# Score pipeline of the cross-attention loop rotated to run two steps ahead, with setup work moved between engines

A Trainium2 kernel in raw Bass, reviewed for correctness before it was run.

## The reference

~~~python
import numpy as np
import jax
import jax.numpy as jnp
def _softmax(x, axis=-1):
    return jax.nn.softmax(x, axis=axis)
def _gelu(x):
    return jax.nn.gelu(x, approximate=True)
def _silu(x):
    return jax.nn.silu(x)
def _sigmoid(x):
    return jax.nn.sigmoid(x)
def _layernorm(x, axis=-1, eps=1e-05):
    m = jnp.mean(x, axis=axis, keepdims=True)
    v = jnp.var(x, axis=axis, keepdims=True)
    return (x - m) / jnp.sqrt(v + eps)
def _scatter_add(tgt, idx, src, axis=0):
    return tgt.at[idx].add(src)
def _segment_sum(src, seg, n):
    return jax.ops.segment_sum(src, seg, n)
kernel_name = 'mk_xattn_ffn_d1_seqx_r8_439370'
def setup_inputs(seed: int=0):
    np.random.seed(seed)
    _w = jnp.asarray
    def _rec_inputs():
        import jax
        import jax.numpy as jnp
        _rk = jax.random.key(seed)
        x = -0.0002928 + 1 * jax.random.normal(jax.random.fold_in(_rk, 1), (1, 1024, 128), jnp.float32)
        _lenS = 1024 - jax.random.randint(jax.random.fold_in(_rk, 7), (1,), 0, max(1, 1024 // 4) + 1, jnp.int32)
        _lenS2 = 6404 - jax.random.randint(jax.random.fold_in(_rk, 8), (1,), 0, max(1, 6404 // 4) + 1, jnp.int32)
        _ctx_1024P = jax.random.normal(jax.random.fold_in(_rk, 11), (1, 16, 128), jnp.float32)
        _ctx_1024c = jax.random.dirichlet(jax.random.fold_in(_rk, 511), 0.3 * jnp.ones((16,), jnp.float32), (1, 6404))
        _ctx_1024t = jnp.einsum('bsk,bkd->bsd', _ctx_1024c, _ctx_1024P)
        _ctx_1024t = _ctx_1024t * jax.lax.rsqrt(jnp.mean(jnp.square(_ctx_1024t)) + 1e-12) * 0.953939
        ctx_1024 = -1.39393e-06 + 0.999914 * (_ctx_1024t + 0.3 * jax.random.normal(jax.random.fold_in(_rk, 611), (1, 6404, 128), jnp.float32))
        _validS = jnp.arange(1024)[None, :] < _lenS[:, None]
        _validS2 = jnp.arange(6404)[None, :] < _lenS2[:, None]
        _causal = jnp.tril(jnp.ones((1024, 1024), dtype=bool))
        mask_BxSxS2_bk1 = jnp.broadcast_to(_validS2[:, None, :], (1, 1024, 6404))
        return (x, ctx_1024, mask_BxSxS2_bk1)
    x, ctx_1024, mask_BxSxS2_bk1 = _rec_inputs()
    def _L0_xattn_setup():
        import jax, jax.numpy as jnp
        import numpy as np
        B, S, D, H = (2, 256, 128, 16)
        HD = D // H
        def _split_heads(x):
            b, s, _ = x.shape
            return x.reshape(b, s, H, HD).transpose(0, 2, 1, 3)
        key = jax.random.key(seed)
        ks = jax.random.split(key, 12)
        scale = 1.0 / np.sqrt(D)
        inp = {'query': jax.random.normal(ks[0], (B, S, D), jnp.float32), 'key': jax.random.normal(ks[1], (B, S, D), jnp.float32), 'value': jax.random.normal(ks[2], (B, S, D), jnp.float32), 'mask': jnp.broadcast_to(jnp.triu(jnp.ones((S, S), jnp.bool_), k=1), (B, S, S)), 'Wq': jax.random.normal(ks[3], (D, D), jnp.float32) * scale, 'bq': jnp.zeros((D,), jnp.float32), 'Wk': jax.random.normal(ks[4], (D, D), jnp.float32) * scale, 'bk': jnp.zeros((D,), jnp.float32), 'Wv': jax.random.normal(ks[5], (D, D), jnp.float32) * scale, 'bv': jnp.zeros((D,), jnp.float32), 'Wo': jax.random.normal(ks[6], (D, D), jnp.float32) * scale, 'bo': jnp.zeros((D,), jnp.float32)}
        return inp
    _L0_xattn_all = _L0_xattn_setup()
    _L0_xattn_in = {k: v for k, v in _L0_xattn_all.items() if k in ('Wq', 'bq', 'Wk', 'bk', 'Wv', 'bv', 'Wo', 'bo')}
    del _L0_xattn_all
    def _L0_ffn_setup():
        import jax, jax.numpy as jnp
        import numpy as np
        NUM_EXPERTS = 8
        TOP_K = 2
        key = jax.random.key(seed)
        ks = jax.random.split(key, 6)
        B, S, D, F = (2, 256, 128, 512)
        E = NUM_EXPERTS
        sd = 1.0 / np.sqrt(D)
        sf = 1.0 / np.sqrt(F)
        return {'x': jax.random.normal(ks[0], (B, S, D), dtype=jnp.float32), 'gate_w': jax.random.normal(ks[1], (E, D), dtype=jnp.float32) * sd, 'w1': jax.random.uniform(ks[2], (F, E, D), dtype=jnp.float32, minval=-sd, maxval=sd), 'b1': jax.random.uniform(ks[3], (E, F), dtype=jnp.float32, minval=-sd, maxval=sd), 'w2': jax.random.uniform(ks[4], (D, E, F), dtype=jnp.float32, minval=-sf, maxval=sf), 'b2': jax.random.uniform(ks[5], (E, D), dtype=jnp.float32, minval=-sf, maxval=sf)}
    _L0_ffn_all = _L0_ffn_setup()
    _L0_ffn_in = {k: v for k, v in _L0_ffn_all.items() if k in ('gate_w', 'w1', 'b1', 'w2', 'b2')}
    del _L0_ffn_all
    return {'x': x, 'ctx_1024': ctx_1024, 'mask_BxSxS2_bk1': mask_BxSxS2_bk1, 'L0_xattn_Wq': _L0_xattn_in['Wq'], 'L0_xattn_bq': _L0_xattn_in['bq'], 'L0_xattn_Wk': _L0_xattn_in['Wk'], 'L0_xattn_bk': _L0_xattn_in['bk'], 'L0_xattn_Wv': _L0_xattn_in['Wv'], 'L0_xattn_bv': _L0_xattn_in['bv'], 'L0_xattn_Wo': _L0_xattn_in['Wo'], 'L0_xattn_bo': _L0_xattn_in['bo'], 'L0_ffn_gate_w': _L0_ffn_in['gate_w'], 'L0_ffn_w1': _L0_ffn_in['w1'], 'L0_ffn_b1': _L0_ffn_in['b1'], 'L0_ffn_w2': _L0_ffn_in['w2'], 'L0_ffn_b2': _L0_ffn_in['b2']}
def reference(x, ctx_1024, mask_BxSxS2_bk1, L0_xattn_Wq, L0_xattn_bq, L0_xattn_Wk, L0_xattn_bk, L0_xattn_Wv, L0_xattn_bv, L0_xattn_Wo, L0_xattn_bo, L0_ffn_gate_w, L0_ffn_w1, L0_ffn_b1, L0_ffn_w2, L0_ffn_b2):
    import jax
    import jax.numpy as jnp
    def _L0_xattn_ref(query, key, value, mask, Wq, bq, Wk, bk, Wv, bv, Wo, bo):
        import jax, jax.numpy as jnp
        import numpy as np
        B, S, D, H = (2, 256, 128, 16)
        HD = D // H
        def _split_heads(x):
            b, s, _ = x.shape
            return x.reshape(b, s, H, HD).transpose(0, 2, 1, 3)
        q = _split_heads(query @ Wq.T + bq)
        k = _split_heads(key @ Wk.T + bk)
        v = _split_heads(value @ Wv.T + bv)
        scores = jnp.einsum('bhqd,bhkd->bhqk', q, k) / jnp.sqrt(jnp.float32(HD))
        scores = jnp.where(mask[:, None, :, :], jnp.finfo(scores.dtype).min, scores)
        attn = jax.nn.softmax(scores, axis=-1)
        ctx = jnp.einsum('bhqk,bhkd->bhqd', attn, v)
        merged = ctx.transpose(0, 2, 1, 3).reshape(query.shape[0], -1, D)
        out = merged @ Wo.T + bo
        return out
    def _L0_ffn_ref(x, gate_w, w1, b1, w2, b2):
        import jax, jax.numpy as jnp
        import numpy as np
        NUM_EXPERTS = 8
        TOP_K = 2
        logits = jnp.einsum('bsd,ed->bse', x, gate_w)
        probs = jax.nn.softmax(logits, axis=-1)
        topk_probs, topk_idx = jax.lax.top_k(probs, TOP_K)
        oh = jax.nn.one_hot(topk_idx, NUM_EXPERTS, dtype=x.dtype)
        h = jnp.einsum('bsd,fed,bske->bskf', x, w1, oh)
        h = h + jnp.take(b1, topk_idx, axis=0)
        h = jax.nn.gelu(h)
        y = jnp.einsum('bskf,def,bske->bskd', h, w2, oh)
        y = y + jnp.take(b2, topk_idx, axis=0)
        out = jnp.sum(y * topk_probs[..., None], axis=-2)
        return out
    x = x + _L0_xattn_ref(_layernorm(x, axis=-1), ctx_1024, ctx_1024, mask_BxSxS2_bk1, L0_xattn_Wq, L0_xattn_bq, L0_xattn_Wk, L0_xattn_bk, L0_xattn_Wv, L0_xattn_bv, L0_xattn_Wo, L0_xattn_bo)
    x = x + _L0_ffn_ref(_layernorm(x, axis=-1), L0_ffn_gate_w, L0_ffn_w1, L0_ffn_b1, L0_ffn_w2, L0_ffn_b2)
    return x
_drawn_inputs = setup_inputs
def setup_inputs(seed=0):
    import zlib
    import numpy as np
    out = dict(_drawn_inputs(seed))
    spreads = {'L0_xattn_bq': (0.0, 0.355),
     'L0_xattn_bk': (0.0, 0.8),
     'L0_xattn_bv': (0.0, 0.1),
     'L0_xattn_bo': (0.0, 0.1)}
    factors = {'L0_ffn_b1': 7.297, 'L0_ffn_b2': 5.16}
    for name, (base, spread) in spreads.items():
        noise = np.random.default_rng([zlib.crc32(name.encode()), seed]).standard_normal(out[name].shape)
        drawn = base * np.exp(spread * noise) if base else spread * noise
        out[name] = jnp.asarray(drawn.astype(out[name].dtype))
    for name, factor in factors.items():
        out[name] = (out[name] * factor).astype(out[name].dtype)
    return out
~~~

## The kernel before

This version passed the check below.

Parts that the change does not touch are left out, as marked.

~~~python
import concourse.bass as bass
from concourse import mybir
from contextlib import ExitStack
F32 = mybir.dt.float32
BF16 = mybir.dt.bfloat16
U8 = mybir.dt.uint8
U16 = mybir.dt.uint16
I32 = mybir.dt.int32
U32 = mybir.dt.uint32
ACT = mybir.ActivationFunctionType
ALU = mybir.AluOpType
AX = mybir.AxisListType
P = 128
S, D, H = 1024, 128, 16
HD = D // H
S2 = 6404
E, F = 8, 512
QT = S // P
FT = F // P
T = -(-S2 // P)
PAD = T * P - S2
KW = T * P
SCALE = float(HD) ** -0.5
BIG = 2.0 ** 100
EPS = 1e-5
MASK_CUTS = [(0, 36), (36, T)]
MASK_ROWS = [(0, 2)] + [(t, t + 1) for t in range(2, QT)]
GATE_STEPS = 13
XE = E + 1
PAIRS = 2 * S
NT = (PAIRS - E) // P + E
ROW = D + 2
XS_CUTS = [(0, 2), (2, 8), (8, 16), (16, NT)]
WST = 1032
COMBOS = [(0, 0), (1, 0), (2, 0), (0, 1), (1, 1), (0, 2), (1, 2)]
Q_RUNS = [(0, 3, 0), (3, 2, 1), (5, 2, 2)]
KEY_RUNS = [(8, 3), (32, 2), (48, 2)]
KEY_DMAS = 2 * len(KEY_RUNS)
G = H // 2
CHUNKS = -(-T // 4)
BF16_ONES = 1.0 + 0x3F80 / 2.0 ** 23
BOUND = 40.0
CTX_CUTS = [(4, 12), (12, 24), (24, 36), (36, T)]
ALL = 255.0 * P
def build(nc, x, ctx_in, mask, Wq, bq, Wk, bk, Wv, bv, Wo, bo, gate_w, w1, b1, w2, b2, out):
    with ExitStack() as es:
        def sb(name, shape, dt):
            return es.enter_context(nc.sbuf_tensor(name, shape, dt))
        def sem(name):
            return es.enter_context(nc.semaphore(name))
        kparts_dram = nc.dram_tensor("kparts_dram", (3, P, P), BF16, kind="Internal").ap()
        qparts_dram = nc.dram_tensor("qparts_dram", (len(COMBOS), P, S), BF16, kind="Internal").ap()
        xs_dram = nc.dram_tensor("xs_dram", (NT * P, ROW), F32, kind="Internal").ap()
        ys_dram = nc.dram_tensor("ys_dram", (PAIRS + 3 * P, D), F32, kind="Internal").ap()
# ... lines 55 to 149 left out
        back = [arenaA[:, 2080:3104], after[:, 4096:5120]]
        lgx = after[:, 1800:1800 + QT * XE].rearrange("p (t e) -> p t e", e=XE)
        soft = after[:, 1872:1872 + QT * XE].rearrange("p (t e) -> p t e", e=XE)
        ln = after[:, 1944:1944 + 6 * QT].rearrange("p (a t) -> p a t", a=6)
        squared = after[:, 2048:3072].rearrange("p (t d) -> p t d", d=D)
        ctxq = after[:, 3072:4096].rearrange("p (t d) -> p t d", d=D)
        ctxqT = after[:, 4096:5120]
        g = after[:, 5120:5888].rearrange("p (a b) -> p a b", a=12)
        epi_e = after[0:E, 3072:4096]
        nmax = early[:, 2736:2784].rearrange("p (a h) -> p a h", a=3)
        csums = early[:, 2720:2720 + CHUNKS]
        q_squares = arenaA[:, 3584:4096].bitcast(BF16).rearrange("p (b k) -> p b k", b=2)
        rowkey = arenaB[:, 1:4, :].rearrange("p a b -> p (a b)")
        pick = w1flat[:, 2560:4096].bitcast(BF16)
        bits = [w1flat[:, 0:64 * 36].bitcast(BF16), early[:, 3136:4096].bitcast(BF16)]
        squares = early[:, 2176:2688].bitcast(BF16).rearrange("p (b k) -> p b k", b=2)
        xs_sb = masks_f32[:, 0:NT * ROW].rearrange("p (j c) -> p j c", c=ROW)
        hT = masks_f32[:, 3000:4024].rearrange("p (b t q) -> p b t q", b=2, t=FT)
        tail = arenaB[:, :, :].rearrange("p a b -> p (a b)")
        before_b = tail[:, 0:64].bitcast(BF16)
        ones_b = tail[:, 64:128].bitcast(BF16)
        steps_j = tail[:, 128:192].rearrange("p (e j) -> p e j", j=QT)
        below = tail[:, 192:256].rearrange("p (e f) -> p e f", f=E)
        wst = tail[:, 256:256 + 3 * WST].rearrange("p (b c) -> p b c", b=3)
        xsT = tail[:, 3352:3608].rearrange("p (b q) -> p b q", b=2)
# ... lines 175 to 190 left out
        bank = es.enter_context(nc.psum_tensor("bank", [P, 8, 512], F32))
# ... lines 192 to 209 left out
        def _(sp):
# ... lines 211 to 239 left out
            for c, reps, part in Q_RUNS:
                sp.dma_start(qparts_dram[c:c + reps].rearrange("c p q -> p c q"),
                             qparts[:, part:part + 1, :].broadcast_to([P, reps, S])).then_inc(s["qw"], 16)
            sp.wait_ge(s["qw"], 16 * len(Q_RUNS))
            for half in range(2):
                for w in range(2):
# ... lines 246 to 273 left out
            with sp.Fori(1, n + 1) as i:
                key_rows(i, 1, s["kch"], s["kw"], s["kr"], s["kc"])
            sp.wait_ge(s["mb"], partial + 1)
            sp.sem_inc(s["sp_at"], 1)
            sp.dma_start(w1raw, w1.rearrange("(a p) e d -> p a e d", p=P)).then_inc(s["w1_in"], 16)
            sp.dma_start(w2raw, w2).then_inc(s["w2_in"], 16)
            sp.wait_ge(s["fill"], 2)
            for b in range(3):
                sp.dma_start(xs_dram.rearrange("(j s) c -> s j c", s=P)[:, b:NT:3, :],
                             fill[:, b:b + 1, :].broadcast_to([P, len(range(b, NT, 3)), ROW])).then_inc(s["xs_fill"], 16)
            sp.wait_ge(s["scat"], 16 * 2 * QT)
            for k, (j0, j1) in enumerate(XS_CUTS):
                sp.dma_start(xs_sb[:, j0:j1, :], xs_dram.rearrange("(j s) c -> s j c", s=P)[:, j0:j1, :]).then_inc(xs_in[k], 16)
            for b in range(3):
                sp.wait_ge(y_out[b], 16 * len(range(b, NT, 3)))
            sp.dma_start(back[0].rearrange("p (t d) -> p t d", d=D), ys_dram[0:S, :].rearrange("(p t) d -> p t d", t=QT)).then_inc(s["acc0"], 16)
            sp.dma_start(back[1].rearrange("p (t d) -> p t d", d=D), ys_dram[S:2 * S, :].rearrange("(p t) d -> p t d", t=QT)).then_inc(s["acc1"], 16)
# ... lines 291 to 294 left out
        def _(pool):
# ... lines 296 to 302 left out
            pool.dma_start(ctx_sb[PAD // 4:P, 0:4, :].rearrange("p j d -> p (j d)"),
                           ctx_in[0, 0:4 * P - PAD, :].rearrange("(p j) d -> p (j d)", j=4)).then_inc(s["ctx_in"], 16)
            nc.gpsimd.memset(ones[:, :], 1.0).then_inc(s["const"], 1)
            nc.gpsimd.memset(gateT[:, E:XE], -1.0 / D).then_inc(s["gxr"], 1)
            pool.wait_ge(s["const"], 3)
# ... lines 308 to 321 left out
            pool.dma_start(b2_sb[:, :], b2).then_inc(s["b2_in"], 16)
            pool.dma_start(bo_all, bo.rearrange("(a n) -> a n", a=1).broadcast_to([P, D])).then_inc(s["b2_in"], 16)
            nc.gpsimd.memset(mask_u8[:, :, 0:PAD], 1).then_inc(s["pad"], 1)
            nc.gpsimd.memset(onesb[:, :], 1.0).then_inc(s["const"], 1)
# ... lines 326 to 328 left out
            pool.wait_ge(s["ln"], 5)
            nc.gpsimd.memset(rowkey, -1.0).then_inc(s["rowkey"], 1)
            pool.wait_ge(s["rowkey"], 1)
            sources = rowkey.rearrange("p (c g w r) -> p c g w r", c=3, g=G, w=2)
            for j, (part, _) in enumerate(COMBOS):
                nc.gpsimd.iota(sources[:, part, :, :, 8 + HD * j:8 + HD * (j + 1)], [[2, G], [1, 2], [H, HD]], base=0, channel_multiplier=0,
                               allow_small_or_imprecise_dtypes=True).then_inc(s["rowkey"], 1)
            nc.gpsimd.memset(shift_rows[:, :], 0.0).then_inc(s["rowkey"], 1)
            pool.wait_ge(s["rowkey"], len(COMBOS) + 2)
            for w in range(2):
                nc.gpsimd.memset(shift_rows[64 * w:64 * w + 1, :], 1.0).then_inc(s["rowkey"], 1)
            for w in range(2):
                nc.gpsimd.memset(qS[64 * w:64 * w + 8, :, :].bitcast(F32), BF16_ONES).then_inc(s["qzero"], 1)
            for w in range(2):
                nc.gpsimd.memset(keys_in[64 * w:64 * w + 8, :, :].bitcast(F32), 0.0).then_inc(s["kzero"], 1)
                pool.wait_ge(s["kzero"], w + 1)
            nc.gpsimd.memset(vcur[:, :, :], 0.0).then_inc(s["vzero"], 1)
            pool.wait_ge(s["vzero"], 1)
            nc.gpsimd.memset(vcur[:, :, HD:HD + 1], 1.0).then_inc(s["vinit"], 1)
            pool.wait_ge(s["q_sb"], 2)
            nc.gpsimd.tensor_copy(qparts[:, 1, :], qres).then_inc(s["q_sb"], 1)
            pool.wait_ge(s["plan_ready"], 1)
            nc.gpsimd.memset(s2row[:, :], float(S2)).then_inc(s["s2"], 1)
            pool.wait_ge(s["bias"], 1)
            nc.gpsimd.tensor_copy(keys_in[0:1, :, :].rearrange("p g k -> p (g k)"), shift_col[0:1, :].broadcast_to([1, G * P])).then_inc(s["bias"], 1)
            n = pool.value_load(plan[0:1, 64:65], min_val=1, max_val=T)
            def tile_in(place, cb, projected, before, values=False):
                tile = pool.value_load(place, min_val=0, max_val=T - 1)
                pool.wait_ge(projected, before)
                if values:
                    pool.wait_ge(s["vn"], before)
                    nc.gpsimd.tensor_copy(keep[:, :], flags[:, 0, bass.ds(tile, 1)]).then_inc(s["kp"], 1)
                    pool.wait_ge(s["kp"], 2 * before + 1)
                    nc.gpsimd.tensor_tensor(bvk[:, :], bv_all[:, :], keep[:, :].broadcast_to([P, D]), ALU.mult).then_inc(s["kp"], 1)
                nc.gpsimd.tensor_copy(cT[:, :], ctx_sb[:, bass.ds(tile, 1), :].rearrange("p a d -> p (a d)")).then_inc(cb, 1)
                return tile
# ... lines 365 to 369 left out
            with pool.If(general):
                pool.wait_ge(s["kv"], 1)
                pool.wait_ge(s["mt"], 2)
                with pool.Fori(0, n) as i:
                    mask_tile(i, tile_in(plan[0:1, bass.ds(i, 1)], s["m_cb"], s["m_kv"], i + 1))
# ... lines 375 to 390 left out
            nc.gpsimd.tensor_tensor(gx[:, :, 0:E], x_gate.rearrange("p (t e) -> p t e", e=E),
                                    stat[:, 4, :].rearrange("p (t a) -> p t a", a=1).broadcast_to([P, QT, E]), ALU.mult).then_inc(s["gxr"], 1)
            nc.gpsimd.tensor_scalar(gx[:, :, E:XE], stat[:, 0, :].rearrange("p (t a) -> p t a", a=1), -1.0 / D, None, ALU.mult).then_inc(s["gxr"], 1)
            pool.wait_ge(s["gxr"], 3)
            nc.gpsimd.tensor_tensor(gx[:, :, :], gx[:, :, :], bo_x.rearrange("p (a e) -> p a e", a=1).broadcast_to([P, QT, XE]), ALU.add).then_inc(s["gxr"], 1)
            nc.gpsimd.tensor_tensor(x_sb[:, :, :], x_sb[:, :, :], bo_all.rearrange("p (a d) -> p a d", a=1).broadcast_to([P, QT, D]), ALU.add).then_inc(s["gxr"], 1)
            pool.wait_ge(s["u_ps"], 2)
            nc.gpsimd.memset(before_b[:, :], 1.0).then_inc(s["tconst"], 1)
# ... lines 399 to 405 left out
            nc.gpsimd.iota(steps_j[:, :, :], [[0, E], [P, QT]], base=0, channel_multiplier=0,
                           allow_small_or_imprecise_dtypes=True).then_inc(s["tconst"], 1)
            pool.wait_ge(s["ac"], n * 8 + 2)
            pool.sem_inc(s["pool_at"], 1)
            nc.gpsimd.iota(tile_idx[:, :, :], [[1, 24], [0, E]], base=0, channel_multiplier=0,
# ... lines 411 to 456 left out
        def _(dve):
# ... lines 458 to 463 left out
            def ors(b, t0, t1):
                c0, c1 = MASK_CUTS[b]
                words = slice(c0 * P // 4, c1 * P // 4)
                for t in range(t0, t1):
                    dve.wait_ge(mask_in[b][t], 16)
                    if t > 1:
                        dve.wait_ge(s["and_"], at["and"])
                    nc.vector.scalar_tensor_tensor(and_acc[:, words], maskw[:, 0, words] if t == 1 else and_acc[:, words], 1, maskw[:, t, words],
                                                   ALU.logical_shift_left, ALU.bitwise_or).then_inc(s["and_"], 1)
                    at["and"] += 1
            def numbers(b):
                c0, c1 = MASK_CUTS[b]
                dve.wait_ge(s["and_"], at["and"])
                nc.vector.tensor_copy(bits[b], and_acc[:, :].bitcast(U8)[:, c0 * P:c1 * P]).then_inc(s["acb"], 1)
            def key_flags(b):
# ... lines 479 to 486 left out
            ors(0, 1, 2)
            dve.wait_ge(s["rowkey"], len(COMBOS) + 4)
            nc.vector.tensor_scalar(pick, rowkey, iota_p[:, :], None, ALU.is_equal).then_inc(s["pick"], 1)
            ors(0, 2, 4)
            dve.wait_ge(s["qk_sb"], 1)
# ... lines 492 to 497 left out
            numbers(0)
            dve.wait_ge(s["qn_ps"], 1)
            nc.vector.tensor_reduce(nmax[:, 0, :], bank[:, 2, 0:P].rearrange("p (t h) -> p h t", h=H), axis=AX.X, op=ALU.max).then_inc(s["bd"], 1)
            nc.vector.tensor_copy(bv_all[:, :], bank[:, 2, P:2 * P]).then_inc(s["kb_sb"], 1)
# ... lines 502 to 518 left out
            dve.wait_ge(s["pl_sb"], 12)
            nc.vector.scalar_tensor_tensor(hot[0:T, :], iota_s[0:T, :], tprod[0:T, 3:4], tcol[0:T, 0:1].broadcast_to([T, 64]), ALU.is_equal, ALU.mult).then_inc(s["pl_sb"], 1)
            dve.wait_ge(s["kn_ps"], CHUNKS)
            nc.vector.tensor_reduce(nmax[:, 2, :], sizes[:, 32:T, :].rearrange("p t h -> p h t"), axis=AX.X, op=ALU.max).then_inc(s["bd"], 1)
            dve.wait_ge(s["pl_ps"], 3)
            nc.vector.tensor_scalar(plan[0:1, 64:65], pb[0:1, 8:9], 1.0, None, ALU.max)
            nc.vector.tensor_copy(plan[0:1, 0:64], pb[0:1, 64:128]).then_inc(s["plan_ready"], 1)
            dve.wait_ge(s["plan_ready"], 1)
            tile0 = dve.value_load(plan[0:1, 0:1], min_val=0, max_val=T - 1)
# ... lines 528 to 572 left out
            dve.wait_ge(s["pl_sb"], 15)
            nc.vector.scalar_tensor_tensor(plan[0:1, 66:67], bound[:, 6:7], bound[:, 5:6], bound[:, 4:5], ALU.mult, ALU.add).then_inc(s["gen_ready"], 1)
            dve.wait_ge(s["mt"], 2)
            nc.vector.tensor_copy(maskT[:, 0, :], maskT_ps).then_inc(s["mc"], 1)
# ... lines 577 to 667 left out
            with dve.If(n - partial):
                with dve.Fori(partial, n) as i:
                    tile_sums(i, False)
            dve.wait_ge(s["ac"], n * 8 + 2)
            dve.sem_inc(s["dve_at"], 1)
            for hf in range(2):
                dve.wait_ge(s["u_ps"], hf + 1)
                U = bank[:, 4 * hf:4 * hf + 4, :].rearrange("p t (k c) -> p (t k) c", c=32)
# ... lines 676 to 685 left out
                nc.vector.tensor_tensor(tmp.rearrange("p (t h) c -> p t h c", h=H), flag.rearrange("p (t h a) -> p t h a", h=H, a=1).broadcast_to([P, 4, H, HD]),
                                        vsumB[:, :].rearrange("p (a h c) -> p a h c", a=1, c=HD).broadcast_to([P, 4, H, HD]), ALU.mult).then_inc(s["u_dve"], 1)
                dve.wait_ge(s["u_dve"], c0 + 3)
                nc.vector.tensor_tensor(cq, tmp, U[:, :, 0:HD], ALU.add)
# ... lines 690 to 775 left out
            dve.wait_ge(s["tile_tab"], 1)
            nc.vector.tensor_tensor(tile_cmp, tiles_upto[0:1, :].rearrange("p (a e) -> p a e", a=1).broadcast_to([1, 24, E]), tile_idx, ALU.is_le).then_inc(s["tile_tab"], 1)
            dve.wait_ge(s["tile_tab"], 2)
            nc.vector.tensor_reduce(tile_e, tile_cmp, axis=AX.X, op=ALU.add).then_inc(s["tile_tab"], 1)
# ... lines 780 to 820 left out
        def _(act):
            nc.scalar.preload_act_table(ACT.Sqrt)
            act.wait_ge(s["gate_in"], 16)
            nc.scalar.activation(gate_c, gate_raw, ACT.Copy, scale=-1.0 / D, accum_out=gate_mid[:, :]).then_inc(s["gmid"], 1)
            act.wait_ge(s["gmid"], 1)
            nc.scalar.activation(gate_c, gate_raw, ACT.Identity, bias=gate_mid[:, :]).then_inc(s["gmid"], 1)
            act.wait_ge(s["row_in"], 64)
            for row, flat in ((0, bq_turned), (1, bk_turned)):
                nc.scalar.activation(flat[:, :].rearrange("p (d h) -> p h d", h=H), brow[0:1, row, :].rearrange("p (h d) -> p h d", d=HD), ACT.Copy).then_inc(s["qk_rows"], 1)
            act.wait_ge(s["wt_ps"], 1)
            nc.scalar.activation(wT[:, 0:4, :], bank[:, 4, :].rearrange("p (a b) -> p a b", a=4), ACT.Copy).then_inc(s["wt_sb"], 1)
            act.wait_ge(s["wt_sb"], 1)
            for which, turn in ((1, wk_turned), (0, wq_turned)):
                nc.scalar.activation(turn[:, :].rearrange("p (d h) -> p h d", h=H), wT[:, which, :].rearrange("p (h d) -> p h d", d=HD), ACT.Copy).then_inc(s["wk_sb"], 1)
            act.wait_ge(s["qk_ps"], 1)
            nc.scalar.activation(qk_col[:, :], bank[:, 6, 0:3], ACT.Copy).then_inc(s["qk_sb"], 1)
            act.wait_ge(s["wt_ps"], 2)
            nc.scalar.activation(gateT[:, 0:E], bank[:, 5, 0:E], ACT.Copy).then_inc(s["wt_sb"], 1)
            act.wait_ge(s["ln"], 5)
            nc.scalar.activation(stat[:, 2, :], stat[:, 1, :], ACT.Sqrt).then_inc(s["sqrt"], 1)
            nc.scalar.activation(b1T[:, :, :].rearrange("p e a -> p a e"), bank[:, 5, 64:64 + FT * E].rearrange("p (a e) -> p a e", a=FT), ACT.Copy).then_inc(s["wt_sb"], 1)
            act.wait_ge(s["qk_sb"], 1)
            act.wait_ge(s["const"], 3)
            nc.scalar.activation(bo_cols, ones[:, 0:P], ACT.Copy, scale=qk_col[:, 2:3]).then_inc(s["gmid"], 1)
            for k in range(2):
                act.wait_ge(s["xnT_ps"], k + 1)
                nc.scalar.activation(xT[:, 512 * k:512 * k + 512], bank[:, 2 + k, :], ACT.Copy).then_inc(s["xT_sb"], 1)
            for c in range(CHUNKS + 1):
                if c == 2:
                    act.wait_ge(s["qk_ps"], 2)
                    nc.scalar.activation(ext[:, 0:2 * XE + QT * E], bank[:, 7, 0:2 * XE + QT * E], ACT.Copy).then_inc(s["qk_sb"], 1)
                if c == 1:
                    act.wait_ge(s["q_ps"], 1)
# ... lines 854 to 857 left out
                        nc.scalar.activation(q_squares[:, k, :], bank[:, 2 + k, :], ACT.Square, bias=qk_col[:, 0:1]).then_inc(s["qsqr"], 1)
                if c < CHUNKS:
                    w = min(512, KW - 512 * c)
                    act.wait_ge(s["cc_ps"], c + 1)
                    nc.scalar.activation(ctxT[:, 512 * c:512 * c + w].rearrange("p (k j) -> p k j", k=P), bank[:, c % 2, 0:w].rearrange("p (j k) -> p k j", k=P),
                                         ACT.Copy, accum_out=csums[:, c:c + 1]).then_inc(s["cc_sb"], 1)
                if c >= 1:
                    w = min(512, KW - 512 * (c - 1))
                    act.wait_ge(s["kk_ps"], c)
                    if c >= 3:
                        act.wait_ge(s["kn_ps"], c - 2)
                    nc.scalar.activation(squares[:, (c - 1) % 2, 0:w], bank[:, 6 + (c - 1) % 2, 0:w], ACT.Square, bias=qk_col[:, 1:2]).then_inc(s["sqr"], 1)
            act.wait_ge(s["qw"], 16 * len(Q_RUNS))
            act.wait_ge(s["qn_ps"], 1)
            nc.scalar.activation(arenaA[:, :].rearrange("p (a b) -> p a b", b=512), ones[:, :].rearrange("p (a b) -> p a b", a=1).broadcast_to([P, 8, 512]), ACT.Copy, scale=0.0).then_inc(s["ac"], 1)
            act.wait_ge(s["plan_ready"], 1)
            first = act.value_load(plan[0:1, 0:1], min_val=0, max_val=T - 1)
            nc.scalar.activation(mbf[:, :, :], mask_u8[:, :, bass.ds(first * P, P)], ACT.Copy).then_inc(s["mb"], 1)
            act.wait_ge(s["bd"], 7)
            nc.scalar.activation(bound[:, 1:2], bound[:, 0:1], ACT.Sqrt, scale=1.02).then_inc(s["bd_sqrt"], 1)
            nc.scalar.preload_act_table(ACT.Exp)
            n = act.value_load(plan[0:1, 64:65], min_val=1, max_val=T)
            act.wait_ge(s["bias"], 1)
            act.wait_ge(s["kzero"], 2)
            nc.scalar.activation(keys_in[64:65, :, :].rearrange("p g k -> p (g k)"), shift_col[64:65, :].broadcast_to([1, G * P]), ACT.Copy).then_inc(s["bias"], 1)
            act.wait_ge(s["kc"], 1)
            for hf in range(2):
                act.wait_ge(s["k0_ps"], hf + 1)
                nc.scalar.activation(keys[:, 4 * hf:4 * hf + 4, :].rearrange("p g k -> p (g k)"), bank[:, 4 + hf, :], ACT.Identity, bias=shift_col[:, :]).then_inc(s["kc"], 1)
            act.sem_inc(s["ex"], 2)
            with act.Fori(0, n) as i:
                for u in range(16):
                    act.wait_ge(s["qk"], i * 16 + u + 18)
                    act.wait_ge(s["pv"], i * 8 + u // 2 + 1)
                    nc.scalar.activation(probs[u % 8], bank[:, 2 * (u % 2):2 * (u % 2) + 2, :].rearrange("p a b -> p (a b)"),
                                         ACT.Exp, scale=SCALE).then_inc(s["ex"], 1)
            nc.scalar.preload_act_table(ACT.Sqrt)
            for hf in range(2):
                act.wait_ge(s["cq_ps"], hf + 1)
                nc.scalar.activation(ctxqT[:, 512 * hf:512 * hf + 512], bank[:, hf, :], ACT.Copy).then_inc(s["cq_sb"], 1)
            for t in range(QT):
                act.wait_ge(s["x2s"], 2 * (t // 4) + 2)
                nc.scalar.activation(squared[:, t, :], x2[:, t, :], ACT.Square, bias=lgx[:, t, E:XE], accum_out=ln[:, 0, t:t + 1]).then_inc(s["gtexp"], 1)
            act.wait_ge(s["sqrt2"], 1)
            nc.scalar.activation(ln[:, 1, :], ln[:, 0, :], ACT.Sqrt).then_inc(s["gtexp"], 1)
            nc.scalar.preload_act_table(ACT.Exp)
            act.wait_ge(s["gt"], GATE_STEPS)
            nc.scalar.activation(soft, soft, ACT.Exp).then_inc(s["gtexp"], 1)
            act.wait_ge(s["xs_fill"], 48)
            for k in range(16):
                if k == 6:
                    act.wait_ge(s["sqrt2"], 7)
                if k in (6, 11):
                    for t in range(4 * (k == 11), 4 * (k == 11) + 4):
                        nc.scalar.activation(rows[1][:, t, 0:D], x2[:, t, :], ACT.Identity, scale=ln[:, 3, t:t + 1], bias=ln[:, 4, t:t + 1]).then_inc(s["cq_sb"], 1)
                act.wait_ge(s["wtb_ps"], k + 1)
                dst = w1T[:, k % 8, :, :] if k < 8 else w2T[:, k - 8, :, :]
                nc.scalar.activation(dst, bank[:, 4 + k % 4, :].rearrange("p (a b) -> p a b", a=FT), ACT.Copy).then_inc(s["wtb_sb"], 1)
            nc.scalar.preload_act_table(ACT.Gelu_apprx_tanh)
            for j in range(NT):
# ... lines 918 to 925 left out
        def _(pe):
# ... lines 927 to 941 left out
            mm(b6[:, 0:1], bq_turned[:, :], ones[0:1, 0:1], start=True, stop=True)
            mm(b6[:, 1:2], bk_turned[:, :], ones[0:1, 0:1], start=True, stop=True).then_inc(s["qk_ps"], 1)
            def normed_turn():
                pe.wait_ge(s["ln"], 10)
# ... lines 946 to 955 left out
            def query_norms():
                pe.wait_ge(s["hs"], 1)
                pe.wait_ge(s["qsqr"], 2)
                for t in range(QT):
                    mm(bank[:, 2, t * H:(t + 1) * H], q_squares[:, t // 4, t % 4 * P:(t % 4 + 1) * P], headsel[:, :], start=True, stop=True)
                mm(bank[:, 2, P:2 * P], ones[0:1, 0:P], brow[0:1, 2, :], start=True, stop=True).then_inc(s["qn_ps"], 1)
            def key_sums(b):
                pe.wait_ge(s["acb"], b + 1)
# ... lines 964 to 980 left out
            def plan_list():
                pe.wait_ge(s["pl_sb"], 13)
                mm(pb[0:1, 64:128], iota_pb[0:T, :], hot[0:T, :], start=True, stop=True)
                mm(pb[0:1, 8:11], onesb[0:T, 0:1], tcol[0:T, 0:3], start=True, stop=True).then_inc(s["pl_ps"], 1)
            def keep_busy(to, times):
                for _ in range(times):
                    mm(to, identb[:, :], pick[:, 0:512], start=True, stop=True)
            cuts = {t0: k for k, (t0, _) in enumerate(CTX_CUTS)}
            def context_turn(c):
                if c >= 2:
                    pe.wait_ge(s["cc_sb"], c - 1)
                for t in range(4 * c, min(4 * c + 4, T)):
                    if t in cuts:
                        pe.wait_ge(ctx_in_s[cuts[t]], 32 if cuts[t] == len(CTX_CUTS) - 1 else 16)
                    last = nc.tensor.transpose(bank[:, c % 2, (t - 4 * c) * P:(t - 4 * c + 1) * P], ctx_sb[:, t, :], ident[:, :])
                last.then_inc(s["cc_ps"], 1)
# ... lines 997 to 1009 left out
            pe.wait_ge(s["hs"], 1)
            for c in range(1, CHUNKS + 2):
                if c == 7:
                    query_norms()
                if c == 2:
                    pe.wait_ge(s["qk_sb"], 2)
                if c == 10:
                    key_sums(0)
                if c == 12:
                    pe.wait_ge(s["kb_sb"], 1)
                    pe.wait_ge(s["bd"], 1)
                    pe.wait_ge(s["pick"], 1)
                    keep_busy(bank[:, 2, :], 11)
                    key_sums(1)
                if c == 13:
                    plan_counts()
                if c == 14:
                    plan_places()
                if c < CHUNKS:
                    context_turn(c)
                if c <= CHUNKS:
                    w = min(512, KW - 512 * (c - 1))
                    pe.wait_ge(s["cc_sb"], c)
                    if c >= 3:
                        pe.wait_ge(s["sqr"], c - 2)
# ... lines 1035 to 1045 left out
            last.then_inc(s["bd_ps"], 1)
            def mask_turn(i):
                pe.wait_ge(s["mb"], i + 1)
                for t in range(QT):
                    last = nc.tensor.transpose(maskT_ps[:, t * P:(t + 1) * P], mbf[:, t, :], identb[:, :])
                last.then_inc(s["mt"], 1)
            def project_keys(i, cb):
                pe.wait_ge(cb, i + 1)
                return mm(b6[:, P:2 * P], wk_turned[:, :], cT[:, :], start=True, stop=True)
            def project_values():
                return mm(b6[:, 2 * P:3 * P], cT[:, :], wT[:, 2, :], start=True, stop=True)
            def project(i, cb, kv, values):
                last = project_keys(i, cb)
                if values:
                    last = project_values()
                last.then_inc(kv, 1)
            project(0, s["cb"], s["kv"], True)
            pe.wait_ge(s["bd"], 6)
            mm(bank[0:1, 3, P:P + H], norms[:, 2:3], ident[0:H, 0:H], start=True, stop=True).then_inc(s["bd_ps"], 1)
            def first_keys(g0, g1):
                for gg in range(g0, g1):
                    for part in range(3):
                        at = (part * G + gg) * P
                        last = mm(bank[:, 4 + gg // 4, gg % 4 * P:(gg % 4 + 1) * P], pick[:, at:at + P], kparts[:, part, :], start=(part == 0), stop=(part == 2))
                last.then_inc(s["k0_ps"], 1)
            keep_busy(bank[:, 7, :], 7)
            pe.wait_ge(s["kch"], 4)
            pe.sem_inc(s["mt"], 1)
            first_keys(0, 4)
            mask_turn(0)
            pe.wait_ge(s["bd"], 9)
            mm(bank[:, 3, 64:65], ones[0:1, 0:P], bound[0:1, 3:4], start=True, stop=True).then_inc(s["bd_row"], 1)
            first_keys(4, G)
            pe.wait_ge(s["gen_ready"], 1)
            general = pe.value_load(plan[0:1, 65:66], min_val=0, max_val=1)
            with pe.If(general):
                n_max = pe.value_load(plan[0:1, 64:65], min_val=1, max_val=T)
                pe.wait_ge(s["mc"], 1)
                pe.wait_ge(s["vn"], 1)
                pe.wait_ge(s["qr"], 64)
                pe.wait_ge(s["qzero"], 2)
                pe.sem_inc(s["m_kv"], 1)
                pe.sem_inc(s["m_qk"], 16)
                pe.sem_inc(s["m_qk"], 1)
                project(0, s["m_cb"], s["m_kv"], False)
                with pe.Fori(0, n_max) as i:
                    pe.wait_ge(s["m_kc"], i + 2)
# ... lines 1093 to 1120 left out
            def hide(u, tile):
                kk = u // 2
                cols = slice(512 * (kk % 2), 512 * (kk % 2) + 512)
                for a in range(2):
                    mm(bank[:, 2 * (u % 2) + a, :], nbig[:, :], maskT[:, bass.ds(tile % 2, 1), cols].rearrange("p a q -> p (a q)"), start=True, stop=False)
            def products(u, hides):
                kk = u // 2
                g, cols = 2 * (kk // 2) + u % 2, slice(512 * (kk % 2), 512 * (kk % 2) + 512)
# ... lines 1129 to 1131 left out
                last.then_inc(s["qk"], 1)
            def scores(i, u, ui, tile, hides):
                pe.wait_ge(s["ex"], i * 16 + ui + 1)
                if hides:
                    hide(u, tile)
                products(u, hides)
            def values(i, k):
                pe.wait_ge(s["ex"], i * 16 + 2 * k + 4)
                pe.wait_ge(s["ac"], i * 8 + k + 1)
                if k == 0:
                    pe.wait_ge(s["vc"], i + 1)
# ... lines 1143 to 1149 left out
            hide(0, 0)
            hide(1, 0)
            pe.wait_ge(s["qr"], 64)
            pe.wait_ge(s["qzero"], 2)
            pe.wait_ge(s["kc"], 2)
            products(0, True)
            products(1, True)
            pe.wait_ge(s["kc"], 3)
            pe.wait_ge(s["cs_sb"], 1)
            mm(bank[0:1, 7, 256:384], csT[:, :], wT[:, 2, :], start=True, stop=True).then_inc(s["cs_ps"], 1)
            pe.wait_ge(s["vn"], 1)
            project(1, s["cb"], s["kv"], True)
            pe.wait_ge(s["cs_sb"], 2)
            pe.wait_ge(s["s2"], 1)
            mm(bank[:, 7, 384:512], ones[0:1, 0:P], vsrow[0:1, :], start=True, stop=False)
            mm(bank[:, 7, 384:512], s2row[0:1, :], brow[0:1, 2, :], start=False, stop=True).then_inc(s["cs_ps"], 1)
            def tile_steps(i, hides):
                for k in range(8):
                    if k == 7:
                        pe.wait_ge(s["kc"], i + 4)
                        if hides:
                            pe.wait_ge(s["mc"], i + 2)
                    scores(i, (2 * k + 2) % 16, 2 * k + 2, i + (k == 7), hides)
                    if k == 3:
                        pe.wait_ge(s["vn"], i + 2)
                        project_keys(i + 2, s["cb"])
                    if k == 5:
                        project_values().then_inc(s["kv"], 1)
                    scores(i, (2 * k + 3) % 16, 2 * k + 3, i + (k == 7), hides)
                    values(i, k)
                    if k == 3 and hides:
                        mask_turn(i + 1)
            keep_busy(bank[:, 4, :], 14)
            n = pe.value_load(plan[0:1, 64:65], min_val=1, max_val=T)
            partial = pe.value_load(plan[0:1, 66:67], min_val=0, max_val=T)
            with pe.If(partial):
                with pe.Fori(0, partial) as i:
                    tile_steps(i, True)
            with pe.If(n - partial):
                with pe.Fori(partial, n) as i:
                    tile_steps(i, False)
            def sums_turn(half):
                for t in range(4 * half, 4 * half + 4):
                    for gg in range(4):
                        last = nc.tensor.transpose(bank[:, t, gg * P:(gg + 1) * P], accU[:, gg, t * P:(t + 1) * P], ident[:, :])
                last.then_inc(s["u_ps"], 1)
            pe.wait_ge(s["ac"], n * 8 + 2)
            pe.wait_ge(s["vc"], n + 1)
            sums_turn(0)
# ... lines 1199 to 1205 left out
                        src = w1raw[:, a, k, :] if k < E else w2raw[:, k - E, a * P:(a + 1) * P]
                        last = nc.tensor.transpose(bank[:, 4 + k % 4, a * P:(a + 1) * P], src, ident[:, :])
                    last.then_inc(s["wtb_ps"], 1)
            for hf in range(2):
                pe.wait_ge(s["u_dve"], 5 * hf + 5)
                for t in range(4 * hf, 4 * hf + 4):
                    last = nc.tensor.transpose(bank[:, t // 4, (t % 4) * P:(t % 4 + 1) * P], ctxq[:, t, :], ident[:, :])
                last.then_inc(s["cq_ps"], 1)
                pe.wait_ge(s["cq_sb"], hf + 1)
                for t in range(4 * hf, 4 * hf + 4):
                    last = mm(bank[:, 2 + t // 2, 256 * (t % 2):256 * (t % 2) + D + XE], ctxqT[:, t * P:(t + 1) * P], wo_x, start=True, stop=True)
                last.then_inc(s["at_ps"], 1)
            keep_busy(b6, 14)
            pe.wait_ge(s["x2s"], 4)
            pe.wait_ge(s["gt"], GATE_STEPS - 1)
            pe.wait_ge(s["tconst"], 7)
            mm(bank[:, 3, 0:QT * E], before_b[:, :], oh_b[:, :], start=True, stop=False)
            for t in range(1, QT):
                last = mm(bank[:, 3, t * E:QT * E], ones_b[:, :], oh_b[:, 0:(QT - t) * E], start=False, stop=(t == QT - 1))
            last.then_inc(s["rank_ps"], 1)
            for t in range(QT):
                last = mm(bank[:, 0, 0:E], ones_b[:, :], oh_b[:, t * E:(t + 1) * E], start=(t == 0), stop=(t == QT - 1))
            last.then_inc(s["rank_ps"], 1)
            expert_weights(0, E)
            expert_weights(E, 2 * E)
# ... lines 1231 to 1275 left out
_INS = ['x', 'ctx_1024', 'mask_BxSxS2_bk1', 'L0_xattn_Wq', 'L0_xattn_bq', 'L0_xattn_Wk', 'L0_xattn_bk', 'L0_xattn_Wv',
        'L0_xattn_bv', 'L0_xattn_Wo', 'L0_xattn_bo', 'L0_ffn_gate_w', 'L0_ffn_w1', 'L0_ffn_b1', 'L0_ffn_w2', 'L0_ffn_b2']
def kernel(**inputs):
# ... lines 1279 to 1284 left out
    for name in _INS:
        a = _np.ascontiguousarray(inputs[name])
        arrays[f"in_{name}_dram"] = a
        args.append(nc.dram_tensor(f"in_{name}_dram", a.shape, _mybir.dt.from_np(a.dtype), kind="ExternalInput").ap())
    args.append(nc.dram_tensor("out_0_dram", (1, S, D), F32, kind="ExternalOutput").ap())
# ... lines 1290 to 1293 left out
~~~

## The change

The change lets the tensor engine issue scores four steps ahead of the value products at the loop boundary. Steps 2 and 3 of the first tile move into the prologue, each trip starts with `values(i, k)`, and the exp engine posts two extra credits for the last trip's surplus scores. Clearing the accumulator moves from the scalar engine to GpSimd, the row-key table shrinks to bf16, the first mask transpose and the register loads are hoisted, and the filler matmuls are re-spread. Startup and the loop back edge should both get shorter with the result unchanged.

~~~diff
--- before.py
+++ after.py
@@ -158,9 +158,9 @@
         epi_e = after[0:E, 3072:4096]
         nmax = early[:, 2736:2784].rearrange("p (a h) -> p a h", a=3)
         csums = early[:, 2720:2720 + CHUNKS]
         q_squares = arenaA[:, 3584:4096].bitcast(BF16).rearrange("p (b k) -> p b k", b=2)
-        rowkey = arenaB[:, 1:4, :].rearrange("p a b -> p (a b)")
+        rowkey = arenaB[:, 1:4, :].rearrange("p a b -> p (a b)")[:, 0:1536].bitcast(BF16)
         pick = w1flat[:, 2560:4096].bitcast(BF16)
         bits = [w1flat[:, 0:64 * 36].bitcast(BF16), early[:, 3136:4096].bitcast(BF16)]
         squares = early[:, 2176:2688].bitcast(BF16).rearrange("p (b k) -> p b k", b=2)
         xs_sb = masks_f32[:, 0:NT * ROW].rearrange("p (j c) -> p j c", c=ROW)
@@ -346,8 +346,11 @@
             pool.wait_ge(s["vzero"], 1)
             nc.gpsimd.memset(vcur[:, :, HD:HD + 1], 1.0).then_inc(s["vinit"], 1)
             pool.wait_ge(s["q_sb"], 2)
             nc.gpsimd.tensor_copy(qparts[:, 1, :], qres).then_inc(s["q_sb"], 1)
+            pool.wait_ge(s["qw"], 16 * len(Q_RUNS))
+            pool.wait_ge(s["qn_ps"], 1)
+            nc.gpsimd.memset(arenaA[:, :], 0.0).then_inc(s["ac"], 1)
             pool.wait_ge(s["plan_ready"], 1)
             nc.gpsimd.memset(s2row[:, :], float(S2)).then_inc(s["s2"], 1)
             pool.wait_ge(s["bias"], 1)
             nc.gpsimd.tensor_copy(keys_in[0:1, :, :].rearrange("p g k -> p (g k)"), shift_col[0:1, :].broadcast_to([1, G * P])).then_inc(s["bias"], 1)
@@ -866,11 +869,8 @@
                     act.wait_ge(s["kk_ps"], c)
                     if c >= 3:
                         act.wait_ge(s["kn_ps"], c - 2)
                     nc.scalar.activation(squares[:, (c - 1) % 2, 0:w], bank[:, 6 + (c - 1) % 2, 0:w], ACT.Square, bias=qk_col[:, 1:2]).then_inc(s["sqr"], 1)
-            act.wait_ge(s["qw"], 16 * len(Q_RUNS))
-            act.wait_ge(s["qn_ps"], 1)
-            nc.scalar.activation(arenaA[:, :].rearrange("p (a b) -> p a b", b=512), ones[:, :].rearrange("p (a b) -> p a b", a=1).broadcast_to([P, 8, 512]), ACT.Copy, scale=0.0).then_inc(s["ac"], 1)
             act.wait_ge(s["plan_ready"], 1)
             first = act.value_load(plan[0:1, 0:1], min_val=0, max_val=T - 1)
             nc.scalar.activation(mbf[:, :, :], mask_u8[:, :, bass.ds(first * P, P)], ACT.Copy).then_inc(s["mb"], 1)
             act.wait_ge(s["bd"], 7)
@@ -890,8 +890,9 @@
                     act.wait_ge(s["qk"], i * 16 + u + 18)
                     act.wait_ge(s["pv"], i * 8 + u // 2 + 1)
                     nc.scalar.activation(probs[u % 8], bank[:, 2 * (u % 2):2 * (u % 2) + 2, :].rearrange("p a b -> p (a b)"),
                                          ACT.Exp, scale=SCALE).then_inc(s["ex"], 1)
+            act.sem_inc(s["ex"], 2)
             nc.scalar.preload_act_table(ACT.Sqrt)
             for hf in range(2):
                 act.wait_ge(s["cq_ps"], hf + 1)
                 nc.scalar.activation(ctxqT[:, 512 * hf:512 * hf + 512], bank[:, hf, :], ACT.Copy).then_inc(s["cq_sb"], 1)
@@ -1018,9 +1019,9 @@
                 if c == 12:
                     pe.wait_ge(s["kb_sb"], 1)
                     pe.wait_ge(s["bd"], 1)
                     pe.wait_ge(s["pick"], 1)
-                    keep_busy(bank[:, 2, :], 11)
+                    keep_busy(bank[:, 2, :], 7)
                     key_sums(1)
                 if c == 13:
                     plan_counts()
                 if c == 14:
@@ -1058,8 +1059,9 @@
                 last = project_keys(i, cb)
                 if values:
                     last = project_values()
                 last.then_inc(kv, 1)
+            keep_busy(bank[:, 7, :], 4)
             project(0, s["cb"], s["kv"], True)
             pe.wait_ge(s["bd"], 6)
             mm(bank[0:1, 3, P:P + H], norms[:, 2:3], ident[0:H, 0:H], start=True, stop=True).then_inc(s["bd_ps"], 1)
             def first_keys(g0, g1):
@@ -1067,17 +1069,18 @@
                     for part in range(3):
                         at = (part * G + gg) * P
                         last = mm(bank[:, 4 + gg // 4, gg % 4 * P:(gg % 4 + 1) * P], pick[:, at:at + P], kparts[:, part, :], start=(part == 0), stop=(part == 2))
                 last.then_inc(s["k0_ps"], 1)
-            keep_busy(bank[:, 7, :], 7)
+            n = pe.value_load(plan[0:1, 64:65], min_val=1, max_val=T)
+            pe.sem_inc(s["mt"], 1)
+            mask_turn(0)
             pe.wait_ge(s["kch"], 4)
-            pe.sem_inc(s["mt"], 1)
             first_keys(0, 4)
-            mask_turn(0)
             pe.wait_ge(s["bd"], 9)
             mm(bank[:, 3, 64:65], ones[0:1, 0:P], bound[0:1, 3:4], start=True, stop=True).then_inc(s["bd_row"], 1)
             first_keys(4, G)
             pe.wait_ge(s["gen_ready"], 1)
+            partial = pe.value_load(plan[0:1, 66:67], min_val=0, max_val=T)
             general = pe.value_load(plan[0:1, 65:66], min_val=0, max_val=1)
             with pe.If(general):
                 n_max = pe.value_load(plan[0:1, 64:65], min_val=1, max_val=T)
                 pe.wait_ge(s["mc"], 1)
@@ -1158,31 +1161,30 @@
             pe.wait_ge(s["cs_sb"], 1)
             mm(bank[0:1, 7, 256:384], csT[:, :], wT[:, 2, :], start=True, stop=True).then_inc(s["cs_ps"], 1)
             pe.wait_ge(s["vn"], 1)
             project(1, s["cb"], s["kv"], True)
+            scores(0, 2, 2, 0, True)
+            scores(0, 3, 3, 0, True)
             pe.wait_ge(s["cs_sb"], 2)
             pe.wait_ge(s["s2"], 1)
             mm(bank[:, 7, 384:512], ones[0:1, 0:P], vsrow[0:1, :], start=True, stop=False)
             mm(bank[:, 7, 384:512], s2row[0:1, :], brow[0:1, 2, :], start=False, stop=True).then_inc(s["cs_ps"], 1)
             def tile_steps(i, hides):
                 for k in range(8):
-                    if k == 7:
+                    values(i, k)
+                    if k == 3 and hides:
+                        mask_turn(i + 1)
+                    if k == 6:
                         pe.wait_ge(s["kc"], i + 4)
                         if hides:
                             pe.wait_ge(s["mc"], i + 2)
-                    scores(i, (2 * k + 2) % 16, 2 * k + 2, i + (k == 7), hides)
-                    if k == 3:
+                    scores(i, (2 * k + 4) % 16, 2 * k + 4, i + (k >= 6), hides)
+                    if k == 2:
                         pe.wait_ge(s["vn"], i + 2)
                         project_keys(i + 2, s["cb"])
-                    if k == 5:
+                    if k == 4:
                         project_values().then_inc(s["kv"], 1)
-                    scores(i, (2 * k + 3) % 16, 2 * k + 3, i + (k == 7), hides)
-                    values(i, k)
-                    if k == 3 and hides:
-                        mask_turn(i + 1)
-            keep_busy(bank[:, 4, :], 14)
-            n = pe.value_load(plan[0:1, 64:65], min_val=1, max_val=T)
-            partial = pe.value_load(plan[0:1, 66:67], min_val=0, max_val=T)
+                    scores(i, (2 * k + 5) % 16, 2 * k + 5, i + (k >= 6), hides)
             with pe.If(partial):
                 with pe.Fori(0, partial) as i:
                     tile_steps(i, True)
             with pe.If(n - partial):
@@ -1214,9 +1216,9 @@
                 pe.wait_ge(s["cq_sb"], hf + 1)
                 for t in range(4 * hf, 4 * hf + 4):
                     last = mm(bank[:, 2 + t // 2, 256 * (t % 2):256 * (t % 2) + D + XE], ctxqT[:, t * P:(t + 1) * P], wo_x, start=True, stop=True)
                 last.then_inc(s["at_ps"], 1)
-            keep_busy(b6, 14)
+            keep_busy(b6, 12)
             pe.wait_ge(s["x2s"], 4)
             pe.wait_ge(s["gt"], GATE_STEPS - 1)
             pe.wait_ge(s["tconst"], 7)
             mm(bank[:, 3, 0:QT * E], before_b[:, :], oh_b[:, :], start=True, stop=False)
~~~

## The check

The check is the build for the chip, then a run in the instruction-level simulator with its race detector on. The run must end, and the outputs must be finite and agree with the reference within bounds. The ways it can end:

A. it passes
B. a data race: two accesses to the same memory (SBUF, PSUM or DRAM) that nothing orders, a PSUM bank conflict among them
C. a semaphore race: a wait that different increments can meet, or an increment or clear that is not ordered with a wait and can change what the wait sees
D. deadlock or hang: instructions wait on each other for ever, whether the build finds the cycle, the simulator stops, or the run times out
E. NaN or inf turns up in an output or on the way
F. wrong values: finite, but they differ from the reference by more than the check allows
G. a read of memory that was never written or still holds another tile's data, or an access out of bounds
H. the build refuses the kernel: no space, an operand or instruction that the hardware rules do not allow, or a check of the builder such as low-precision accumulation
I. the chip stops the program with an error

## The review, before the run

**PE order in the rotated loop.** The old stream was s2 s3 v0 s4 s5 v1 … s14 s15 v6 s16 s17 v7. The new stream is the same sequence, with s2 s3 hoisted into the prologue and the next tile's s18 s19 placed after v7. Keys for tile i+1 are awaited at k == 6 (`s["kc"], i + 4`), ahead of s16. `project_keys` still follows s8 and `project_values` still follows s12. `mask_turn(i + 1)` still follows v3.

**Hides.** Steps 2 and 3 of tile 0 are now always hidden, and so are steps 2 and 3 of tile `partial`. Both masks are transposed, and `mc >= i + 2` precedes the later pair. An unmasked tile adds zero. Safe.

**Prologue deadlock.** `scores(0, 2, …)` needs `ex >= 3`, which is two credits plus exp 0. Exp 0 needs product 0 and the initial `pv` credits. Those credits are posted in omitted code, probably by PE itself. No cycle is visible.

**Surplus scores.** s18 and s19 now read `qS` and `keys` after v7, so `ac >= 8n+2` no longer covers them. In the visible code DVE and Pool next wait on `u_ps`, and ACT waits on `cq_ps`. PE raises both after s19. Safe as shown.

**`ex` counts.** ACT gives 2 + 16n through the loop. At i = n-1 the PE waits are:
- s16: 16n+1
- s17: 16n+2
- v7: 16n+2
- s18: 16n+3
- s19: 16n+4

The new `act.sem_inc(s["ex"], 2)` makes the total 16n+4, so nothing hangs.

**Order of the `ex` increments.** This is the place that deserves the least trust. The last two exps raise `ex` when they complete. The added `sem_inc` is a standalone instruction straight after the loop, with no wait on `ex`. The Trainium skill's PSUM page says a sequencer instruction waits only for earlier engine instructions to be dispatched, so its increment is no completion signal.

After exp 13 the count is 16n. If the two credits land while exps 14 and 15 are in flight, `ex` reads 16n+2. The waits of s16, s17 and v7 are then met by the wrong increments. s16 and s17 would overwrite banks 0–3 while ACT reads them, and v7 would read `probs[6]` and `probs[7]` before they are written.

The old loop never exceeded 16n+2 and needed no trailing credit. The first `act.sem_inc(s["ex"], 2)` precedes all exps, so it is harmless. Elsewhere the author waits first: `dve.wait_ge(s["ac"], n * 8 + 2)` stands before `dve.sem_inc(s["dve_at"], 1)`. The missing line is a wait for `ex >= 16 * n + 2` on ACT.

**Zeroing `arenaA` on Pool.** `qw >= 48` covers the DMA reads of `qparts`, and through SP the writes behind them. `qn_ps` covers PE's reads of `q_squares`. `ac` still gets one increment. Its second initial increment is in omitted code. If that was ordered only through ACT's later `mb`, it would now be loose.

**bf16 `rowkey`.** It needs 3·8·2·64 = 3072 elements, which is 1536 fp32 columns. Values run from -1 to 14+1+112 = 127, all exact in bf16. The comparison against `iota_p` is unchanged.

**Hoisted loads.** `n` is read after `project(0, …)` waited on `cb`, which follows `plan_ready`. `partial` is read after `gen_ready`. Safe.

**`mask_turn(0)` moved up.** It needs `mb >= 1`, which depends only on `plan_ready`. `pe.sem_inc(s["mt"], 1)` still precedes it.

**`keep_busy(bank[:, 7, :], 4)`.** It now runs before the wait on `bd >= 6`. ACT's squares of bank 7 should be finished by the key-norm waits. The bank used by the norm transposes is not shown, so a small collision risk remains.

**Numerics.** The arithmetic is unchanged.

Chances: A 0.35, B 0.11, C 0.43, D 0.04, E 0.01, F 0.02, G 0.01, H 0.02, I 0.01.

Forecast: C

## The result

The version failed with a semaphore race.

~~~text
SemaphoreRace: PE (I-3476) waits for semaphore $159 ex >= 161, which can be met by Activation (I-2339) (incremented it to 161) and also by Activation (I-2347) (incremented it to 164): on hardware the wait may pass after either.
~~~

## The repair

A later version passed the same check. Against the failing version:

~~~diff
--- before.py
+++ after.py
@@ -885,18 +885,19 @@
                 act.wait_ge(s["k0_ps"], hf + 1)
                 nc.scalar.activation(keys[:, 4 * hf:4 * hf + 4, :].rearrange("p g k -> p (g k)"), bank[:, 4 + hf, :], ACT.Identity, bias=shift_col[:, :]).then_inc(s["kc"], 1)
             act.sem_inc(s["ex"], 2)
             with act.Fori(0, n) as i:
                 for u in range(16):
                     act.wait_ge(s["qk"], i * 16 + u + 18)
                     act.wait_ge(s["pv"], i * 8 + u // 2 + 1)
                     nc.scalar.activation(probs[u % 8], bank[:, 2 * (u % 2):2 * (u % 2) + 2, :].rearrange("p a b -> p (a b)"),
                                          ACT.Exp, scale=SCALE).then_inc(s["ex"], 1)
+            act.wait_ge(s["pv"], n * 8 + 4)
             act.sem_inc(s["ex"], 2)
             nc.scalar.preload_act_table(ACT.Sqrt)
             for hf in range(2):
                 act.wait_ge(s["cq_ps"], hf + 1)
                 nc.scalar.activation(ctxqT[:, 512 * hf:512 * hf + 512], bank[:, hf, :], ACT.Copy).then_inc(s["cq_sb"], 1)
             for t in range(QT):
                 act.wait_ge(s["x2s"], 2 * (t // 4) + 2)
                 nc.scalar.activation(squared[:, t, :], x2[:, t, :], ACT.Square, bias=lgx[:, t, E:XE], accum_out=ln[:, 0, t:t + 1]).then_inc(s["gtexp"], 1)
             act.wait_ge(s["sqrt2"], 1)
~~~

## Why

**The fault.** The cause is one added line, the standalone `act.sem_inc(s["ex"], 2)` right after ACT's exp loop. Nothing between the last exp and that line makes ACT wait for the exps to finish.

**The numbers.** ACT posts 2 credits before the loop, 16 increments per trip, and now 2 more after it, so the total is 16n + 4. The tool shows the trailing increment bringing `ex` to 164, so n = 10 in that run, provided no omitted line raises `ex`. In the last trip i = 9.

- Exp u = 13 brings the count to 2 + 144 + 14 = 160.
- Exp u = 14 brings it to 161, which fits I-2339.
- Exp u = 15 brings it to 162.
- The trailing `sem_inc` brings it to 164, which fits I-2347.

The wait for 161 is the one in `scores` at k = 6: `pe.wait_ge(s["ex"], i * 16 + ui + 1)` with ui = 16 gives 144 + 17. The `values` waits, `i * 16 + 2 * k + 4`, are always even, so none of them asks for 161.

**The order of events.** The exp increments fire on completion, through `.then_inc`. The `sem_inc` is a separate instruction, and of exp 15 only the dispatch is sure to come before it. Before that dispatch ACT waits for the product of step 15, and PE issues that product once `ex` is at 160, that is, once exp 13 is done. Exp 14 can therefore still be running when exp 15 is dispatched and the two credits are posted. The count then reads 162 with neither exp finished.

The wait for 161 passes on the wrong increment. The waits for 162, in step 17 and in `values(i, 7)`, have the same exposure. In the simulated order the credits landed last, at 164, and the tool reports that another order was possible.

**The repair.** It adds one line before the credits: `act.wait_ge(s["pv"], n * 8 + 4)`. The exp wait `i * 8 + u // 2 + 1` with eight `probs` slots implies four initial `pv` credits, so this level means that all 8n value products are done, v7 of the last trip included.

In PE's stream, steps 16 and 17 come before v7, and v7 waits for 16n + 2. That level is now reachable only by completed exps. So the waits for 161 and 162 have already passed when the credits appear, and only the credits can meet the waits of s18 and s19 (163 and 164). This is a true ordering and cures the fault. The printed waits show no deadlock from it, because v7 needs none of the credits, and the repaired version passed.

No other line of the change was altered, and the repaired version passed. The move of the `arenaA` clear, the bf16 `rowkey`, the hoisted loads, the moved `mask_turn(0)` and the `keep_busy` counts therefore have nothing to do with the failure.

**Not settled.** Part of the body of `values` and the initial credits for `pv` and `qk` are omitted; their values are inferred from the waits. Whether a wait on `ex >= 16 * n + 2` in ACT would also have satisfied the checker was not run. Nothing shows whether the failing run's outputs were right.

## On a chip

It could do harm on a chip. The Trainium skill's PSUM page lists semaphore operations as sequencer instructions that wait only for earlier engine work to be dispatched. The early credits could let PE write banks 0–3 while ACT still reads them, which that page says raises a collision error and corrupts data, and could let v7 use `probs[6]` and `probs[7]` too soon. This rests on that page and on the printed waits; no chip run is shown.

## The review in hindsight

The forecast was right and named the line. The deciding step was to separate increments made on completion from a standalone one: "its increment is no completion signal", followed by the count "After exp 13 the count is 16n" and the waits of s16, s17 and v7.

One link was missing. The review wrote "If the two credits land while exps 14 and 15 are in flight" without asking whether the waits ahead of exp 15 already close that window. They do not: the product of step 15 needs only `ex >= 16 * i + 16`, which exp 13 supplies, so exp 15 can be dispatched while exp 14 runs. Working that out would have justified more than 0.43 for C against 0.35 for A.

The wait it proposed, `ex >= 16 * n + 2`, would hold the credits until the exps finish, but it does not make PE pass its waits first, as the repair's `pv` wait does. It was not run. The other doubts, about the second `ac` increment and bank 7 in `keep_busy`, are answered for the check by the repaired version, which left those lines alone and passed.

## What to carry to other kernels

When a pipeline is rotated and a loop's tail needs extra credits, check what orders the standalone increment after the completion increments on the same semaphore. Following them in one engine's program is not enough, because a standalone increment waits only for the dispatch of earlier engine work. List every wait whose level the credits could reach early, and check that a signal shows those waits to have passed, or the completion increments that they count to have landed, before the credits are posted, as `pv` does here. A correct total count shows that no wait on that semaphore asks for more than is ever posted; it does not rule out a circular wait, and it says nothing about which increment meets which wait.
